# A change to a kernel

A Trainium2 kernel in raw Bass. Each change is traced through the code before it is run; then its result is given, and at the end why.

## The inputs

From the reference program:

~~~python
kernel_name = 'mk_seq_postln_d1_jaxref_r8_f0b19b'
~~~

The reference program's inputs, by name, type and shape:

~~~text
L0_attn_u: float32 [16, 256, 256]
L0_attn_W_in: float32 [256, 1288]
L0_attn_conv_w: float32 [4, 768]
L0_attn_conv_b: float32 [768]
L0_attn_dt_bias: float32 [8]
L0_attn_A_log: float32 [8]
L0_attn_D: float32 [8]
L0_attn_norm_scale: float32 [512]
L0_attn_W_out: float32 [512, 256]
L0_ffn_gate_W_packed: int32 [2048, 128]
L0_ffn_gate_scales: float32 [2048, 8]
L0_ffn_up_W_packed: int32 [2048, 128]
L0_ffn_up_scales: float32 [2048, 8]
L0_ffn_down_W_packed: int32 [256, 1024]
L0_ffn_down_scales: float32 [256, 64]
~~~

## The kernel

This version passes the check below. Parts that the changes do not touch are left out, as marked.

~~~python
from contextlib import ExitStack
import concourse.bass as bass
from concourse import mybir
ALU = mybir.AluOpType
ACT = mybir.ActivationFunctionType
F32 = mybir.dt.float32
F32R = mybir.dt.float32r
I32 = mybir.dt.int32
U16 = mybir.dt.uint16
BF16 = mybir.dt.bfloat16
P = 128
EPS = 1e-5
QUARTER_BITS = 124 << 7
USES = (["uT0", "uT1", "dt", "x4", "x5", "x0", "x1", "x2", "x3", "z0", "z1", "z2", "z3", "CB0", "XT0",
         "D0a", "D0b", "Y0", "XT1", "D1a", "D1b", "Y1", "Yoff0", "CB1", "gT0", "XT2", "D2a", "D2b",
         "op0", "gT1", "Y2", "XT3", "D3a", "D3b", "op1", "gT2", "Y3", "Yoff1", "op2", "gT3", "op3"])
CONV_ORDER = (4, 5, 0, 1, 2, 3)
SLOTS = [["uT"], ["dt", "x4", "x5"], ["x0", "x1"], ["x2", "x3"], ["z0", "z1"], ["z2", "z3"],
         ["CB0", "R0", "XT0"], ["D0"], ["R1", "Y0", "XT1"], ["D1"], ["R2", "Y1", "CB1", "gT0", "XT2"], ["D2"],
         ["R3", "op0", "gT1", "Y2", "XT3"], ["D3"], ["op1", "gT2", "Y3"], ["op2", "gT3"], ["op3", "ln1"]]
def stages(rest, slots=len(SLOTS)):
    order, at = [], 0
    for n, slot in enumerate(SLOTS):
        order += [(name, None) for name in slot]
        upto = min((n + 1) * len(rest) // slots, len(rest))
        order += [(None, r) for r in rest[at:upto]]
        at = upto
    return order
class Signal:
    def __init__(self, sem, per, base=0, step=1):
        self.sem, self.per, self.base, self.step = sem, per, base, step
    def at(self, group, k):
        return group * (self.per * self.step) + (self.base + k) * self.step
def wait(eng, signal, group, k):
    value = signal.at(group, k)
    if not isinstance(value, int) or value > 0:
        eng.wait_ge(signal.sem, value)
def mamba_ffn_kernel(nc, u, W_in, conv_w, conv_b, dt_bias, A_log, D, norm_scale, W_out,
                     gate_p, gate_s, up_p, up_s, down_p, down_s, out):
    BATCH, SEQ, DM = u.shape
    DI = norm_scale.shape[0]
    H = D.shape[0]
    HP = DI // H
    NIN = W_in.shape[1]
    FF = gate_p.shape[0]
    TOK = 512
    NT = TOK // P
    GROUPS = BATCH * SEQ // TOK
    KT = DM // P
    JT = DI // P
    CT = (NIN - H - DI) // P
    NF = FF // P
    UNITS = 12
# ... lines 54 to 57 left out
    with ExitStack() as ctx:
        def sb(name, shape, dt=F32):
            return ctx.enter_context(nc.sbuf_tensor(name, shape, dt))
        def sig(name, per, base=0, step=1):
            return Signal(ctx.enter_context(nc.semaphore(name)), per, base, step)
# ... lines 63 to 71 left out
        chan = sb("chan", [P, 34])
        dtb, a_neg, d_bc = sb("dtb", [P, H]), sb("a_neg", [P, H]), sb("d_bc", [P, H])
        half, eps, inv_di = sb("minus_half", [P, NT]), sb("eps", [P, NT]), sb("inv_di", [P, 1])
        g_sc, u_sc = sb("g_sc", [P, NF * 8]), sb("u_sc", [P, NF * 8])
        d_sc = sb("d_sc", [P, 2, 64])
        u_sb = sb("u_sb", [P, NT, DM])
        uT_hi, uT_lo = sb("uT_hi", [P, KT, TOK], F32R), sb("uT_lo", [P, KT, TOK], F32R)
        R_hi = uT_hi[:, :, :].rearrange("p k (h l) -> p (k h) l", l=P)
        R_lo = uT_lo[:, :, :].rearrange("p k (h l) -> p (k h) l", l=P)
        xbc = sb("xbc", [P, CT, TOK])
        zs = sb("zs", [P, NT, DI])
# ... lines 83 to 91 left out
        ssq, ms, rms_v, rms = (sb(name, [P, NT]) for name in ("ssq", "mean_square", "rms_v", "rms"))
        gT_hi, gT_lo = sb("gT_hi", [P, DI], F32R), sb("gT_lo", [P, DI], F32R)
        bn6, mv = sb("bn6", [P, NT, 6]), sb("mv", [P, NT, 2])
        lnv, lnr = sb("lnv", [P, NT]), sb("lnr", [P, NT])
# ... lines 96 to 100 left out
        fbn6, fmv = sb("fbn6", [P, NT, 6]), sb("fmv", [P, NT, 2])
        flnv, flnr = sb("flnv", [P, NT]), sb("flnr", [P, NT])
# ... lines 103 to 110 left out
        MB = [ctx.enter_context(nc.psum_tensor(f"mixer{b}", [P, 512], F32)) for b in range(4)]
        GB = ctx.enter_context(nc.psum_tensor("gate_bank", [P, 512], F32))
        UB = ctx.enter_context(nc.psum_tensor("up_bank", [P, 512], F32))
        OB = [ctx.enter_context(nc.psum_tensor(f"down{b}", [P, 512], F32)) for b in range(2)]
# ... lines 115 to 120 left out
        crt = sig("consts_rounded", 0)
        a_exp = sig("a_exp", 0)
        win_ok, wout_ok = sig("win_split", 0), sig("wout_split", 0)
# ... lines 124 to 129 left out
        wt_lo = sig("weights_lo", 0)
        u_in = sig("u_in", 1, step=16)
        uT_h, uT_l = sig("uT_hi_done", 2), sig("uT_lo_done", 2)
        dt_abs, dt_exp, dt_step = sig("dt_abs", 1), sig("dt_exp", 1), sig("dt_step", 18)
        dA_ok = sig("dA_split", 1)
        conv0, conv = sig("conv_first_tap", 6), sig("conv_taps", 18)
        xbc_ok, zs_ok = sig("xbc_ready", 6), sig("zs_ready", 4)
        R_ok, dec_ok, W_ok = sig("R_ready", 4), sig("decay_ready", 8), sig("W_ready", 4)
        cb_act, cb_ok = sig("cb_scalar_part", 2), sig("cb_ready", 2)
        x_ok, xt_ok = sig("xdt_ready", 4), sig("xtail_ready", 2)
        y_step = sig("y_step", 16)
        ssq_ok, rms_step = sig("ssq_ready", 4), sig("rms_step", 12)
        gT_h, gT_l = sig("gT_hi_done", 4), sig("gT_lo_done", 4)
        r_ok, ln_bn, ln_mv, ln_pow, h_ok = (sig("residual", 4), sig("ln_stats", 4), sig("ln_mean_var", 4),
                                            sig("ln_pow", 2), sig("h_ready", 4))
        G_ready, U_ready = sig("gate_ready", 17, UNITS), sig("up_ready", 17, UNITS)
        hres_ok = sig("h_res_ready", 1, step=16)
        hT_h, hT_l = sig("hT_hi_done", 2), sig("hT_lo_done", 2)
        gelu_ok, inter_ok = sig("gelu_ready", 16), sig("inter_ready", 16)
        in_h, in_l, down_ok = sig("inter_hi", 16), sig("inter_lo", 16), sig("down_done", 16)
        o_sum, o_bn, o_mv, o_pow, o_ok = (sig("out_residual", 4), sig("out_stats", 4), sig("out_mean_var", 4),
                                          sig("out_pow", 2), sig("out_ready", 4))
        stored = sig("stored", 1, step=16)
        def bank(use):
            return MB[USES.index(use) % 4]
        def ready(use):
            n = USES.index(use)
            return bank_ready[n % 4], n // 4 + 1
        def wait_ready(eng, use, g):
            s, k = ready(use)
            wait(eng, s, g, k)
# ... lines 161 to 169 left out
        def wait_bank(eng, use, g):
            n = USES.index(use)
            if n >= 4:
                s, k = read_by[USES[n - 4]]
                wait(eng, s, g, k)
            else:
                s, k = read_by[USES[n::4][-1]]
                wait(eng, s, g - 1, k)
        def f32(ap):
            return ap.bitcast(F32)
        ffn_items = [("F1", 0)] + [("unit", n) for n in range(NF)] + [("down", NF - 1), ("final", 0)]
        prep_items = [("prep", n) for n in range(UNITS)]
        def prep_dst(n, a):
            kind, i = n // 4, n % 4
            if kind < 2:
                return [w[:, a, i * 512:(i + 1) * 512].rearrange("p (q m) -> p q m", q=4)
                        for w in ((wg_hi, wg_lo), (wu_hi, wu_lo))[kind]]
            t0 = 8 * (i % 2) + a
            return [w[:, t0:t0 + 7:2, (i // 2) * P:(i // 2 + 1) * P] for w in (wd_hi, wd_lo)]
        block = ctx.enter_context(nc.Block())
        @block.sync
        def _(sp):
            sp.dma_start(rows[0:24, :], conv_w.rearrange("i (c p) -> (i c) p", p=P)).then_inc(const_in.sem, 16)
            sp.dma_start(rows[24:30, :], conv_b.rearrange("(c p) -> c p", p=P)).then_inc(const_in.sem, 16)
            sp.dma_start(rows[30:34, :], norm_scale.rearrange("(c p) -> c p", p=P)).then_inc(const_in.sem, 16)
            sp.dma_start(dtb[:, :], dt_bias.partition_broadcast(P)).then_inc(const_in.sem, 16)
            sp.dma_start(a_neg[:, :], A_log.partition_broadcast(P)).then_inc(const_in.sem, 16)
            sp.dma_start(d_bc[:, :], D.partition_broadcast(P)).then_inc(const_in.sem, 16)
            sp.dma_start(u_sb[:, :, :], u_v[0]).then_inc(u_in.sem, 16)
            sp.dma_start(win_raw, W_in.rearrange("(k p) n -> p k n", p=P)).then_inc(win_in.sem, 16)
            for sc, src in ((g_sc, gate_s), (u_sc, up_s)):
                sp.dma_start(sc[:, :].rearrange("p (b c) -> p b c", b=NF // 2),
                             src.rearrange("(b p a) c -> p b (a c)", p=P, a=2)).then_inc(const_in.sem, 16)
            sp.dma_start(d_sc[:, :, :], down_s.rearrange("(t p) b -> p t b", p=P)).then_inc(const_in.sem, 16)
            def load_codes(n):
                if n >= 2:
                    wait(sp, cstep, 0, 8 * (n - 1))
                kind, i = n // 4, n % 4
                if kind < 2:
                    src = (gate_p, up_p)[kind].rearrange("(b p a) j -> p b (a j)", p=P, a=2)[:, 2 * i:2 * i + 2, :]
                    dst = raw[:, n % 2, :].rearrange("p (b j) -> p b j", b=2)
                else:
                    src = down_p.rearrange("(t p) j -> p t j", p=P)[:, i // 2, (i % 2) * 512:(i % 2) * 512 + 512]
                    dst = raw[:, n % 2, :]
                sp.dma_start(dst, src).then_inc(codes_in[n % 2].sem, 16)
            load_codes(0)
            load_codes(1)
            sp.dma_start(wout_raw, W_out.rearrange("(j p) d -> p j d", p=P)).then_inc(wout_in.sem, 16)
            for n in range(2, UNITS):
                load_codes(n)
            def wait_for(*rises):
                values = [s.at(g, k) for s, g, k in rises]
                values = [v if isinstance(v, int) else sp.to_reg(v) for v in values]
                sp.wait_ge(win_in.sem, 16)
                for (s, _, _), v in zip(rises, values):
                    sp.wait_ge(s.sem, v)
            def load_u(g):
                wait_for((r_ok, g - 1, 4))
                sp.dma_start(u_sb[:, :, :], u_v[g]).then_inc(u_in.sem, 16)
            def store(f):
                wait_for((o_ok, f, 4))
                sp.dma_start(out_v[f], h_res[:, :, :]).then_inc(stored.sem, 16)
            def keep_h(f):
                wait_for((h_ok, f, 4), *([(stored, f, 0)] if not isinstance(f, int) or f > 0 else []))
                sp.dma_start(h_res[:, :, :], h_sb[:, :, :]).then_inc(hres_ok.sem, 16)
            load_u(1)
            keep_h(0)
            with sp.Fori(1, GROUPS - 1) as g:
                load_u(g + 1)
                store(g - 1)
                keep_h(g)
            store(GROUPS - 2)
            keep_h(GROUPS - 1)
            store(GROUPS - 1)
            wait(sp, stored, GROUPS - 1, 1)
        @block.tensor
        def _(pe):
            def mm3(dst, left, right, first, last):
                (lh, ll), (rh, rl) = left, right
                nc.tensor.matmul(dst, lh, rh, start=first, stop=False, skip_group_check=True)
                nc.tensor.matmul(dst, lh, rl, start=False, stop=False, skip_group_check=True)
                return nc.tensor.matmul(dst, ll, rh, start=False, stop=last, skip_group_check=True)
            def mixer(name, g):
                kind, i = name.rstrip("0123456789"), name[-1]
                i = int(i) if i.isdigit() else 0
                if kind == "uT":
                    wait(pe, u_in, g, 1)
                    for k in range(KT):
# ... lines 258 to 346 left out
            def down(n, f):
                wait(pe, in_l, f, n + 1)
                for t in range(NT):
                    mm = mm3(OB[t // 2][:, (t % 2) * DM:(t % 2 + 1) * DM],
                             [x[:, n % 2, t * P:(t + 1) * P] for x in (in_hi, in_lo)],
                             [w[:, n, :] for w in (wd_hi, wd_lo)], n == 0 and t % 2 == 0, n == NF - 1)
                mm.then_inc(down_ok.sem, 1)
            def ffn(kind, n, f):
                if kind == "F1":
                    wait(pe, h_ok, f, 4)
                    for k, (b, done) in enumerate(((GB, G_ready), (UB, U_ready))):
                        for t in range(NT):
                            mm = nc.tensor.transpose(b[:, t * P:(t + 1) * P], h_sb[:, t, k::2], ident[:, :])
                        mm.then_inc(done.sem, 1)
                elif kind == "unit":
                    if n == 0:
                        wait(pe, hT_l, f, 2)
                    for wh, wl, b, done, read in ((wg_hi, wg_lo, GB, G_ready, gelu_ok),
                                                  (wu_hi, wu_lo, UB, U_ready, inter_ok)):
                        if n:
                            wait(pe, read, f, n)
                        for k in range(KT):
                            mm = mm3(b[:, :], [w[:, k, n * P:(n + 1) * P] for w in (wh, wl)],
                                     [x[:, k, :] for x in (hT_hi, hT_lo)], k == 0, k == KT - 1)
                        mm.then_inc(done.sem, 1)
                    if n:
                        down(n - 1, f)
                elif kind == "down":
                    down(n, f)
            def prep(n):
                wait(pe, deq, 0, 2 * n + 2)
                for a, (b, done) in enumerate(((GB, G_ready), (UB, U_ready))):
                    if n:
                        pe.wait_ge(wt_lo.sem, 2 * n - 1 + a)
                    for q in range(4):
                        mm = nc.tensor.transpose(b[:, q * P:(q + 1) * P], wdq[:, a, q * P:(q + 1) * P], ident[:, :])
                    mm.then_inc(done.sem, 1)
            pe.wait_ge(consts.sem, 5)
            pe.wait_ge(const_in.sem, 16 * 9)
            nc.tensor.transpose(MB[0][:, 0:34], rows, ident[0:34, 0:34]).then_inc(bank_ready[0].sem, 1)
            pe.wait_ge(crt.sem, 3)
            for name, item in stages(prep_items, 12):
                if name:
                    if name == "dt":
                        pe.wait_ge(win_ok.sem, 2)
                    if name == "CB0":
                        pe.wait_ge(crt.sem, 4)
                    if name == "op0":
                        pe.wait_ge(wout_ok.sem, 1)
                    if name[0] != "R":
                        mixer(name, 0)
                else:
                    prep(item[1])
            pe.wait_ge(wt_lo.sem, 2 * UNITS)
            with pe.Fori(1, GROUPS) as g:
                for name, item in stages(ffn_items):
                    if name:
                        if name[0] != "R":
                            mixer(name, g)
                    else:
                        ffn(*item, g - 1)
            for item in ffn_items:
                ffn(*item, GROUPS - 1)
        @block.scalar
        def _(act):
            def silu(n, g):
                c = CONV_ORDER[n]
                wait(act, conv, g, 3 * n + 3)
                nc.scalar.activation(xbc[:, c, :], xbc[:, c, :], ACT.Silu).then_inc(xbc_ok.sem, 1)
            def mixer(name, g):
                kind, i = name.rstrip("0123456789"), name[-1]
                i = int(i) if i.isdigit() else 0
                if kind == "uT":
                    wait_ready(act, "D3b", g - 1)
                    for k in range(KT):
                        wait_ready(act, f"uT{k}", g)
                        nc.scalar.activation(uT_hi[:, k, :], bank(f"uT{k}")[:, :], ACT.Copy).then_inc(uT_h.sem, 1)
                elif kind == "dt":
                    wait(act, dt_abs, g, 1)
                    nc.scalar.activation(dte[:, :], dta[:, :], ACT.Exp, scale=-1.0).then_inc(dt_exp.sem, 1)
                elif kind == "x":
                    n = CONV_ORDER.index(i)
                    wait_ready(act, f"x{i}", g)
                    wait_ready(act, "XT3", g - 1)
                    nc.scalar.activation(xbc[:, i, :], bank(f"x{i}")[:, :], ACT.Identity,
                                         bias=chan[:, 24 + i:25 + i],
                                         scale=chan[:, 18 + i:19 + i]).then_inc(conv0.sem, 1)
                    if n:
                        silu(n - 1, g)
                elif kind == "z":
                    if i == 0:
                        silu(CT - 1, g)
                    wait_ready(act, f"z{i}", g)
                    wait_ready(act, f"gT{i}", g - 1)
                    wait(act, ssq_ok, g - 1, i + 1)
                    nc.scalar.activation(zs[:, i, :], bank(f"z{i}")[:, :], ACT.Silu).then_inc(zs_ok.sem, 1)
                elif kind == "CB":
                    wait_ready(act, f"CB{i}", g)
                    if i:
                        wait_ready(act, "Yoff0", g)
                    else:
                        wait_ready(act, "Yoff1", g - 1)
                    nc.scalar.activation(cb[:, 1, :], bank(f"CB{i}")[:, P:2 * P], ACT.Copy)
                    nc.scalar.activation(e2[:, i, :], bank(f"CB{i}")[:, 3 * P:3 * P + H],
                                         ACT.Exp).then_inc(cb_act.sem, 1)
                elif kind == "D":
                    if i:
                        wait_ready(act, f"Y{i - 1}", g)
                    else:
                        wait_ready(act, "Y3", g - 1)
                    for n, use in enumerate((f"D{i}a", f"D{i}b")):
                        wait_ready(act, use, g)
                        nc.scalar.activation(dec[:, 4 * n:4 * n + 4, :],
                                             bank(use)[:, :].rearrange("p (h l) -> p h l", h=4),
                                             ACT.Exp).then_inc(dec_ok.sem, 1)
                elif kind == "gT":
                    wait(act, y_step, g, (3, 8, 11, 16)[i])
                    nc.scalar.activation(y[:, i % 2, :], zs[:, i, :], ACT.Square,
                                         accum_out=ssq[:, i:i + 1]).then_inc(ssq_ok.sem, 1)
                    wait_ready(act, f"gT{i}", g)
                    if i:
                        wait_ready(act, f"op{i - 1}", g)
                    else:
                        wait_ready(act, "op3", g - 1)
                    nc.scalar.activation(gT_hi[:, :], bank(f"gT{i}")[:, :], ACT.Copy).then_inc(gT_h.sem, 1)
            def inter_hi(n, f):
                wait(act, inter_ok, f, n + 1)
                if n >= 2:
                    wait(act, down_ok, f, n - 1)
                nc.scalar.activation(in_hi[:, n % 2, :], act_sb[:, n % 2, :], ACT.Copy).then_inc(in_h.sem, 1)
            def ffn(kind, n, f):
                if kind == "F1":
                    for k, (b, done) in enumerate(((GB, G_ready), (UB, U_ready))):
                        wait(act, done, f, 1)
                        nc.scalar.activation(hT_hi[:, k, :], b[:, :], ACT.Copy).then_inc(hT_h.sem, 1)
                elif kind == "unit":
                    if n:
                        inter_hi(n - 1, f)
                    wait(act, G_ready, f, n + 2)
                    if n >= 2:
                        wait(act, in_l, f, n - 1)
                    nc.scalar.activation(act_sb[:, n % 2, :], GB[:, :], ACT.Gelu_apprx_tanh).then_inc(gelu_ok.sem, 1)
                elif kind == "down":
                    inter_hi(n, f)
            def prep(n):
                for a, (b, done) in enumerate(((GB, G_ready), (UB, U_ready))):
                    act.wait_ge(done.sem, n + 1)
                    dst, _ = prep_dst(n, a)
                    nc.scalar.activation(dst, b[:, :].rearrange("p (q m) -> p q m", q=4),
                                         ACT.Copy).then_inc(wt_hi.sem, 1)
            act.wait_ge(const_in.sem, 16 * 9)
            nc.scalar.activation(a_neg[:, :], a_neg[:, :], ACT.Exp).then_inc(a_exp.sem, 1)
            act.wait_ge(win_in.sem, 16)
            for k in range(KT):
                nc.scalar.activation(win_hi[:, k, :], win_raw[:, k, :], ACT.Copy).then_inc(win_top.sem, 1)
            act.wait_ge(wsc.sem, 4)
            nc.scalar.activation(wout_hi[:, :, :], wout_raw, ACT.Copy).then_inc(wout_top.sem, 1)
            for name, item in stages(prep_items, 12):
                if name:
                    if name == "x4":
                        act.wait_ge(crt.sem, 4)
                        act.wait_ge(win_ok.sem, 2)
                    if name == "z0":
                        act.wait_ge(wout_ok.sem, 1)
                    mixer(name, 0)
                else:
                    prep(item[1])
            with act.Fori(1, GROUPS) as g:
                for name, item in stages(ffn_items):
                    if name:
                        mixer(name, g)
                    else:
                        ffn(*item, g - 1)
            for item in ffn_items:
                ffn(*item, GROUPS - 1)
        @block.vector
        def _(dve):
            tt, ts, stt = nc.vector.tensor_tensor, nc.vector.tensor_scalar, nc.vector.scalar_tensor_tensor
            def head(ap):
                return ap.rearrange("p (h c) -> p h c", h=H)
            def mixer(name, g):
                kind, i = name.rstrip("0123456789"), name[-1]
                i = int(i) if i.isdigit() else 0
                if kind == "uT":
                    for k in range(KT):
                        wait(dve, uT_h, g, k + 1)
# ... lines 533 to 536 left out
                    def link(ins):
                        n[0] += 1
                        ins.then_inc(dt_step.sem, 1)
                        wait(dve, dt_step, g, n[0])
# ... lines 541 to 570 left out
                                  ALU.mult, ALU.add)
                        ins.then_inc(conv.sem, 1)
                        wait(dve, conv, g, 3 * n + d)
                elif kind == "CB":
                    wait(dve, cb_act, g, i + 1)
                    tt(cb[:, 0, :], bank(f"CB{i}")[:, 0:P], tri[:, :], ALU.mult)
                    tt(cb[:, 2, :], bank(f"CB{i}")[:, 2 * P:3 * P], tri[:, :], ALU.mult).then_inc(cb_ok.sem, 1)
                elif kind == "XT":
                    use = f"XT{i}"
# ... lines 580 to 640 left out
            def inter_lo(n, f):
                wait(dve, in_h, f, n + 1)
                tt(in_lo[:, n % 2, :], act_sb[:, n % 2, :], f32(in_hi[:, n % 2, :]), ALU.subtract)\
                    .then_inc(in_l.sem, 1)
            def ffn(kind, n, f):
                if kind == "F1":
                    for k, b in enumerate((GB, UB)):
                        wait(dve, hT_h, f, k + 1)
                        tt(hT_lo[:, k, :], b[:, :], f32(hT_hi[:, k, :]), ALU.subtract).then_inc(hT_l.sem, 1)
                elif kind == "unit":
                    if n:
                        inter_lo(n - 1, f)
                    wait(dve, gelu_ok, f, n + 1)
                    wait(dve, U_ready, f, n + 2)
                    tt(act_sb[:, n % 2, :], UB[:, :], act_sb[:, n % 2, :], ALU.mult).then_inc(inter_ok.sem, 1)
                elif kind == "down":
                    inter_lo(n, f)
                elif kind == "final":
                    wait(dve, down_ok, f, NF)
                    wait(dve, hres_ok, f, 1)
                    for t in range(NT):
                        tt(h_res[:, t, :], OB[t // 2][:, (t % 2) * DM:(t % 2 + 1) * DM], h_res[:, t, :],
                           ALU.add).then_inc(o_sum.sem, 1)
                    norm(h_res, fbn6, fmv, flnr, (o_sum, o_bn, o_mv, o_pow, o_ok), f)
            def prep(n):
                src = raw16[:, n % 2, :]
                c2 = code.rearrange("p a j -> p (a j)")
                o2 = other.rearrange("p a j -> p (a j)")
                s0 = 8 * n
                dve.wait_ge(codes_in[n % 2].sem, 16 * (n // 2 + 1))
                if n:
                    wait(dve, deq, 0, 2 * n)
                ts(code[:, 0, :], src, 7, 6, ALU.bitwise_and, ALU.logical_shift_left).then_inc(cstep.sem, 1)
                ts(code[:, 1, :], src, 0x70, 2, ALU.bitwise_and, ALU.logical_shift_left).then_inc(cstep.sem, 1)
                wait(dve, cstep, 0, s0 + 2)
                ts(c2, c2, QUARTER_BITS, None, ALU.bitwise_or).then_inc(cstep.sem, 1)
                wait(dve, cstep, 0, s0 + 3)
                ts(o2.bitcast(BF16), c2.bitcast(BF16), 2.0, -0.25, ALU.mult, ALU.add).then_inc(cstep.sem, 1)
                wait(dve, cstep, 0, s0 + 4)
                tt(c2.bitcast(BF16), c2.bitcast(BF16), o2.bitcast(BF16), ALU.min).then_inc(cstep.sem, 1)
                wait(dve, cstep, 0, s0 + 5)
                ts(other[:, 0, :], src, 8, 12, ALU.bitwise_and, ALU.logical_shift_left).then_inc(cstep.sem, 1)
                ts(other[:, 1, :], src, 0x80, 8, ALU.bitwise_and, ALU.logical_shift_left).then_inc(cstep.sem, 1)
                wait(dve, cstep, 0, s0 + 7)
                tt(c2, c2, o2, ALU.bitwise_or).then_inc(cstep.sem, 1)
                for a, b in enumerate((GB, UB)):
                    dve.wait_ge(wt_hi.sem, 2 * n + a + 1)
                    hi, lo = prep_dst(n, a)
                    tt(lo, b[:, :].rearrange("p (q m) -> p q m", q=4), f32(hi), ALU.subtract)\
                        .then_inc(wt_lo.sem, 1)
            dve.wait_ge(consts.sem, 5)
            nc.vector.tensor_copy(tri_r[:, :], tri[:, :]).then_inc(crt.sem, 1)
            ts(after_r[:, :], tri[:, :], -1.0, 1.0, ALU.mult, ALU.add).then_inc(crt.sem, 1)
            dve.wait_ge(bank_ready[0].sem, 1)
            nc.vector.tensor_copy(chan[:, :], MB[0][:, 0:34]).then_inc(crt.sem, 1)
            dve.wait_ge(crt.sem, 3)
            dve.wait_ge(a_exp.sem, 1)
            ts(a_neg[:, :], a_neg[:, :], -1.0, None, ALU.mult).then_inc(crt.sem, 1)
            dve.wait_ge(wout_in.sem, 16)
            for j in range(JT):
                ts(wout_raw[:, j, :], wout_raw[:, j, :], chan[:, 30 + j:31 + j], None, ALU.mult)\
                    .then_inc(wsc.sem, 1)
            for k in range(KT):
                dve.wait_ge(win_top.sem, k + 1)
                tt(win_lo[:, k, :], win_raw[:, k, :], f32(win_hi[:, k, :]), ALU.subtract).then_inc(win_ok.sem, 1)
            dve.wait_ge(wout_top.sem, 1)
            tt(wout_lo[:, :, :], wout_raw, f32(wout_hi[:, :, :]), ALU.subtract).then_inc(wout_ok.sem, 1)
            for name, item in stages(prep_items, 12):
                if name:
                    if name == "op0":
                        wait(dve, U_ready, -1, 17)
                    mixer(name, 0)
                else:
                    prep(item[1])
            with dve.Fori(1, GROUPS) as g:
                for name, item in stages(ffn_items):
                    if name:
                        mixer(name, g)
                    else:
                        ffn(*item, g - 1)
            for item in ffn_items:
                ffn(*item, GROUPS - 1)
        @block.gpsimd
        def _(pool):
            tt, ts = nc.gpsimd.tensor_tensor, nc.gpsimd.tensor_scalar
            def rsqrt(dst, tmp, var, signal, g, k, n):
                tt(tmp, var, eps[:, 0:n], ALU.add).then_inc(signal.sem, 1)
                wait(pool, signal, g, k)
                tt(dst, tmp, half[:, 0:n], ALU.pow).then_inc(signal.sem, 1)
            def mixer(name, g):
                kind, i = name.rstrip("0123456789"), name[-1]
                i = int(i) if i.isdigit() else 0
                if kind == "R":
                    if i:
                        wait_ready(pool, f"D{i - 1}b", g)
                    else:
                        wait_ready(pool, "z3", g)
                    wait(pool, dA_ok, g, 1)
                    mask = tri[:, :].unsqueeze(1).to_broadcast([P, H, P])
                    for R, step in ((R_hi, dA_hi), (R_lo, dA_lo)):
                        ins = tt(R, mask, f32(step[:, i, :]).unsqueeze(2).to_broadcast([P, H, P]), ALU.mult)
                    ins.then_inc(R_ok.sem, 1)
                elif kind == "gT":
                    wait(pool, ssq_ok, g, i + 1)
                    tt(ms[:, i:i + 1], ssq[:, i:i + 1], inv_di[:, :], ALU.mult).then_inc(rms_step.sem, 1)
                    wait(pool, rms_step, g, 3 * i + 1)
                    rsqrt(rms[:, i:i + 1], rms_v[:, i:i + 1], ms[:, i:i + 1], rms_step, g, 3 * i + 2, 1)
                elif kind == "ln":
                    wait(pool, ln_mv, g, 4)
                    rsqrt(lnr[:, :], lnv[:, :], mv[:, :, 1], ln_pow, g, 1, NT)
            def ffn(kind, n, f):
                if kind == "final":
                    wait(pool, o_mv, f, 4)
                    rsqrt(flnr[:, :], flnv[:, :], fmv[:, :, 1], o_pow, f, 1, NT)
            def prep(n):
                sc = (g_sc[:, (n % 4) * 32:(n % 4 + 1) * 32], u_sc[:, (n % 4) * 32:(n % 4 + 1) * 32],
                      d_sc[:, (n % 4) // 2, (n % 2) * 32:(n % 2 + 1) * 32])[n // 4]
                wait(pool, cstep, 0, 8 * n + 8)
                if n:
                    pool.wait_ge(U_ready.sem, n)
                for a in range(2):
                    tt(wdq[:, a, :].rearrange("p (b k) -> p b k", b=32),
                       code[:, a, :].bitcast(BF16).rearrange("p (b k) -> p b k", b=32),
                       sc.unsqueeze(2).to_broadcast([P, 32, 16]), ALU.mult).then_inc(deq.sem, 1)
            nc.gpsimd.memset(ident[:, :], 0.0).then_inc(consts.sem, 1)
            nc.gpsimd.memset(tri[:, :], 1.0).then_inc(consts.sem, 1)
            nc.gpsimd.memset(half[:, :], -0.5)
            nc.gpsimd.memset(eps[:, :], EPS)
            nc.gpsimd.memset(inv_di[:, :], 1.0 / DI).then_inc(consts.sem, 1)
            pool.wait_ge(consts.sem, 3)
            nc.gpsimd.affine_select(out=ident[:, :], in_=ident[:, :], compare_op=ALU.not_equal, fill=1.0, base=0,
                                    pattern=[[-1, P]], channel_multiplier=1).then_inc(consts.sem, 1)
            nc.gpsimd.affine_select(out=tri[:, :], in_=tri[:, :], compare_op=ALU.is_ge, fill=0.0, base=0,
                                    pattern=[[1, P]], channel_multiplier=-1).then_inc(consts.sem, 1)
            pool.wait_ge(consts.sem, 5)
            pool.wait_ge(const_in.sem, 16 * 9)
            for sc in (g_sc[:, :], u_sc[:, :], d_sc[:, :, :]):
                ts(sc, sc, 4.0, None, ALU.mult).then_inc(quad.sem, 1)
            pool.wait_ge(quad.sem, 3)
            for name, item in stages(prep_items, 12):
                if name:
                    mixer(name, 0)
                else:
                    prep(item[1])
            with pool.Fori(1, GROUPS) as g:
                for name, item in stages(ffn_items):
                    if name:
                        mixer(name, g)
                    else:
                        ffn(*item, g - 1)
            for item in ffn_items:
                ffn(*item, GROUPS - 1)
_INS = ["L0_attn_u", "L0_attn_W_in", "L0_attn_conv_w", "L0_attn_conv_b", "L0_attn_dt_bias", "L0_attn_A_log",
        "L0_attn_D", "L0_attn_norm_scale", "L0_attn_W_out", "L0_ffn_gate_W_packed", "L0_ffn_gate_scales",
        "L0_ffn_up_W_packed", "L0_ffn_up_scales", "L0_ffn_down_W_packed", "L0_ffn_down_scales"]
_OUTS = [((16, 256, 256), "float32")]
def kernel(**inputs):
# ... lines 798 to 803 left out
    for name in _INS:
        a = _np.ascontiguousarray(inputs[name])
        arrays[f"in_{name}_dram"] = a
        args.append(nc.dram_tensor(f"in_{name}_dram", a.shape, _mybir.dt.from_np(a.dtype), kind="ExternalInput").ap())
    for i, (shape, dtype) in enumerate(_OUTS):
        dt = _mybir.dt.from_np(_np.dtype(dtype))
        args.append(nc.dram_tensor(f"out_{i}_dram", shape, dt, kind="ExternalOutput").ap())
# ... lines 811 to 815 left out
~~~

## The check

Each version is built for the chip and then run in the instruction-level simulator with its race detector on. The run must end, and the outputs must be finite and agree with the reference within bounds. A version can fail by a data race, a semaphore race, a deadlock, NaN or inf, wrong values, a read of memory that it has not written, or a refusal by the build. The simulator fills memory that was never written with NaN and refuses most reads of bytes that still belong to an earlier tile.

## Change 1, to the kernel above

~~~diff
--- before.py
+++ after.py
@@ -15,17 +15,21 @@
          "D0a", "D0b", "Y0", "XT1", "D1a", "D1b", "Y1", "Yoff0", "CB1", "gT0", "XT2", "D2a", "D2b",
          "op0", "gT1", "Y2", "XT3", "D3a", "D3b", "op1", "gT2", "Y3", "Yoff1", "op2", "gT3", "op3"])
 CONV_ORDER = (4, 5, 0, 1, 2, 3)
-SLOTS = [["uT"], ["dt", "x4", "x5"], ["x0", "x1"], ["x2", "x3"], ["z0", "z1"], ["z2", "z3"],
-         ["CB0", "R0", "XT0"], ["D0"], ["R1", "Y0", "XT1"], ["D1"], ["R2", "Y1", "CB1", "gT0", "XT2"], ["D2"],
+SLOTS = [["dt", "x4", "x5"], ["x0", "x1"], ["x2", "x3"], ["z0", "z1"], ["z2", "z3"], ["CB0", "R0", "XT0"],
+         ["D0"], ["R1", "Y0", "XT1"], ["D1"], ["R2", "Y1", "CB1", "gT0", "XT2"], ["D2"],
          ["R3", "op0", "gT1", "Y2", "XT3"], ["D3"], ["op1", "gT2", "Y3"], ["op2", "gT3"], ["op3", "ln1"]]
-def stages(rest, slots=len(SLOTS)):
+BEFORE_H = [n for n, slot in enumerate(SLOTS) if "op0" in slot][0]
+def stages(kind, count, slots):
     order, at = [], 0
     for n, slot in enumerate(SLOTS):
-        order += [(name, None) for name in slot]
-        upto = min((n + 1) * len(rest) // slots, len(rest))
-        order += [(None, r) for r in rest[at:upto]]
+        order += [("mixer", name) for name in slot]
+        upto = min((n + 1) * count // slots, count)
+        order += [(kind, r) for r in range(at, upto)]
         at = upto
     return order
+def split_name(name):
+    kind = name.rstrip("0123456789")
+    return kind, int(name[len(kind):] or 0)
 class Signal:
     def __init__(self, sem, per, base=0, step=1):
         self.sem, self.per, self.base, self.step = sem, per, base, step
@@ -72,6 +76,7 @@
         chan = sb("chan", [P, 34])
         dtb, a_neg, d_bc = sb("dtb", [P, H]), sb("a_neg", [P, H]), sb("d_bc", [P, H])
         half, eps, inv_di = sb("minus_half", [P, NT]), sb("eps", [P, NT]), sb("inv_di", [P, 1])
+        eps4 = sb("eps4", [P, 1])
         g_sc, u_sc = sb("g_sc", [P, NF * 8]), sb("u_sc", [P, NF * 8])
         d_sc = sb("d_sc", [P, 2, 64])
         u_sb = sb("u_sb", [P, NT, DM])
@@ -133,6 +138,7 @@
         dt_abs, dt_exp, dt_step = sig("dt_abs", 1), sig("dt_exp", 1), sig("dt_step", 18)
         dA_ok = sig("dA_split", 1)
         conv0, conv = sig("conv_first_tap", 6), sig("conv_taps", 18)
+        x_tanh, z_tanh = sig("x_tanh", 6), sig("z_tanh", 4)
         xbc_ok, zs_ok = sig("xbc_ready", 6), sig("zs_ready", 4)
         R_ok, dec_ok, W_ok = sig("R_ready", 4), sig("decay_ready", 8), sig("W_ready", 4)
         cb_act, cb_ok = sig("cb_scalar_part", 2), sig("cb_ready", 2)
@@ -177,8 +183,28 @@
                 wait(eng, s, g - 1, k)
         def f32(ap):
             return ap.bitcast(F32)
-        ffn_items = [("F1", 0)] + [("unit", n) for n in range(NF)] + [("down", NF - 1), ("final", 0)]
-        prep_items = [("prep", n) for n in range(UNITS)]
+        def run(g, last, mixer, ffn, prep=None):
+            for kind, item in stages(*(("prep", UNITS, BEFORE_H) if prep else ("unit", NF, len(SLOTS)))):
+                if kind == "mixer":
+                    mixer(item, g)
+                elif kind == "prep":
+                    prep(item)
+                else:
+                    ffn(kind, item, g - 1)
+            if not last:
+                mixer("uT", g + 1)
+            if not prep:
+                ffn("down", NF - 2, g - 1)
+            ffn("F1", 0, g)
+            if not prep:
+                ffn("down", NF - 1, g - 1)
+                ffn("final", 0, g - 1)
+        def run_end(ffn):
+            for n in range(NF):
+                ffn("unit", n, GROUPS - 1)
+            for n in (NF - 2, NF - 1):
+                ffn("down", n, GROUPS - 1)
+            ffn("final", 0, GROUPS - 1)
         def prep_dst(n, a):
             kind, i = n // 4, n % 4
             if kind < 2:
@@ -250,8 +276,7 @@
                 nc.tensor.matmul(dst, lh, rl, start=False, stop=False, skip_group_check=True)
                 return nc.tensor.matmul(dst, ll, rh, start=False, stop=last, skip_group_check=True)
             def mixer(name, g):
-                kind, i = name.rstrip("0123456789"), name[-1]
-                i = int(i) if i.isdigit() else 0
+                kind, i = split_name(name)
                 if kind == "uT":
                     wait(pe, u_in, g, 1)
                     for k in range(KT):
@@ -354,6 +379,11 @@
             def ffn(kind, n, f):
                 if kind == "F1":
                     wait(pe, h_ok, f, 4)
+                    if isinstance(f, int) and f == 0:
+                        pe.wait_ge(wt_lo.sem, 2 * UNITS)
+                    else:
+                        wait(pe, gelu_ok, f - 1, NF)
+                        wait(pe, inter_ok, f - 1, NF)
                     for k, (b, done) in enumerate(((GB, G_ready), (UB, U_ready))):
                         for t in range(NT):
                             mm = nc.tensor.transpose(b[:, t * P:(t + 1) * P], h_sb[:, t, k::2], ident[:, :])
@@ -369,10 +399,18 @@
                             mm = mm3(b[:, :], [w[:, k, n * P:(n + 1) * P] for w in (wh, wl)],
                                      [x[:, k, :] for x in (hT_hi, hT_lo)], k == 0, k == KT - 1)
                         mm.then_inc(done.sem, 1)
-                    if n:
-                        down(n - 1, f)
+                    if n >= 2:
+                        down(n - 2, f)
                 elif kind == "down":
                     down(n, f)
+            def first_mixer(name, g):
+                if name == "dt":
+                    pe.wait_ge(win_ok.sem, 2)
+                if name == "CB0":
+                    pe.wait_ge(crt.sem, 5)
+                if name == "op0":
+                    pe.wait_ge(wout_ok.sem, 1)
+                mixer(name, g)
             def prep(n):
                 wait(pe, deq, 0, 2 * n + 2)
                 for a, (b, done) in enumerate(((GB, G_ready), (UB, U_ready))):
@@ -384,38 +422,24 @@
             pe.wait_ge(consts.sem, 5)
             pe.wait_ge(const_in.sem, 16 * 9)
             nc.tensor.transpose(MB[0][:, 0:34], rows, ident[0:34, 0:34]).then_inc(bank_ready[0].sem, 1)
-            pe.wait_ge(crt.sem, 3)
-            for name, item in stages(prep_items, 12):
-                if name:
-                    if name == "dt":
-                        pe.wait_ge(win_ok.sem, 2)
-                    if name == "CB0":
-                        pe.wait_ge(crt.sem, 4)
-                    if name == "op0":
-                        pe.wait_ge(wout_ok.sem, 1)
-                    if name[0] != "R":
-                        mixer(name, 0)
-                else:
-                    prep(item[1])
-            pe.wait_ge(wt_lo.sem, 2 * UNITS)
-            with pe.Fori(1, GROUPS) as g:
-                for name, item in stages(ffn_items):
-                    if name:
-                        if name[0] != "R":
-                            mixer(name, g)
-                    else:
-                        ffn(*item, g - 1)
-            for item in ffn_items:
-                ffn(*item, GROUPS - 1)
+            pe.wait_ge(crt.sem, 4)
+            mixer("uT", 0)
+            run(0, False, first_mixer, ffn, prep)
+            with pe.Fori(1, GROUPS - 1) as g:
+                run(g, False, mixer, ffn)
+            run(GROUPS - 1, True, mixer, ffn)
+            run_end(ffn)
         @block.scalar
         def _(act):
-            def silu(n, g):
+            def tanh(n, g):
                 c = CONV_ORDER[n]
                 wait(act, conv, g, 3 * n + 3)
-                nc.scalar.activation(xbc[:, c, :], xbc[:, c, :], ACT.Silu).then_inc(xbc_ok.sem, 1)
+                wait(act, ssq_ok, g - 1, NT)
+                if n >= 2:
+                    wait(act, xbc_ok, g, n - 1)
+                nc.scalar.activation(y[:, n % 2, :], xbc[:, c, :], ACT.Tanh).then_inc(x_tanh.sem, 1)
             def mixer(name, g):
-                kind, i = name.rstrip("0123456789"), name[-1]
-                i = int(i) if i.isdigit() else 0
+                kind, i = split_name(name)
                 if kind == "uT":
                     wait_ready(act, "D3b", g - 1)
                     for k in range(KT):
@@ -432,14 +456,15 @@
                                          bias=chan[:, 24 + i:25 + i],
                                          scale=chan[:, 18 + i:19 + i]).then_inc(conv0.sem, 1)
                     if n:
-                        silu(n - 1, g)
+                        tanh(n - 1, g)
                 elif kind == "z":
                     if i == 0:
-                        silu(CT - 1, g)
+                        tanh(CT - 1, g)
                     wait_ready(act, f"z{i}", g)
                     wait_ready(act, f"gT{i}", g - 1)
                     wait(act, ssq_ok, g - 1, i + 1)
-                    nc.scalar.activation(zs[:, i, :], bank(f"z{i}")[:, :], ACT.Silu).then_inc(zs_ok.sem, 1)
+                    nc.scalar.activation(zs[:, i, :], bank(f"z{i}")[:, :], ACT.Tanh, scale=0.5)\
+                        .then_inc(z_tanh.sem, 1)
                 elif kind == "CB":
                     wait_ready(act, f"CB{i}", g)
                     if i:
@@ -486,7 +511,7 @@
                     if n >= 2:
                         wait(act, in_l, f, n - 1)
                     nc.scalar.activation(act_sb[:, n % 2, :], GB[:, :], ACT.Gelu_apprx_tanh).then_inc(gelu_ok.sem, 1)
-                elif kind == "down":
+                elif kind == "down" and n == NF - 1:
                     inter_hi(n, f)
             def prep(n):
                 for a, (b, done) in enumerate(((GB, G_ready), (UB, U_ready))):
@@ -494,6 +519,13 @@
                     dst, _ = prep_dst(n, a)
                     nc.scalar.activation(dst, b[:, :].rearrange("p (q m) -> p q m", q=4),
                                          ACT.Copy).then_inc(wt_hi.sem, 1)
+            def first_mixer(name, g):
+                if name == "x4":
+                    act.wait_ge(crt.sem, 5)
+                    act.wait_ge(win_ok.sem, 2)
+                if name == "z0":
+                    act.wait_ge(wout_ok.sem, 1)
+                mixer(name, g)
             act.wait_ge(const_in.sem, 16 * 9)
             nc.scalar.activation(a_neg[:, :], a_neg[:, :], ACT.Exp).then_inc(a_exp.sem, 1)
             act.wait_ge(win_in.sem, 16)
@@ -501,32 +533,23 @@
                 nc.scalar.activation(win_hi[:, k, :], win_raw[:, k, :], ACT.Copy).then_inc(win_top.sem, 1)
             act.wait_ge(wsc.sem, 4)
             nc.scalar.activation(wout_hi[:, :, :], wout_raw, ACT.Copy).then_inc(wout_top.sem, 1)
-            for name, item in stages(prep_items, 12):
-                if name:
-                    if name == "x4":
-                        act.wait_ge(crt.sem, 4)
-                        act.wait_ge(win_ok.sem, 2)
-                    if name == "z0":
-                        act.wait_ge(wout_ok.sem, 1)
-                    mixer(name, 0)
-                else:
-                    prep(item[1])
-            with act.Fori(1, GROUPS) as g:
-                for name, item in stages(ffn_items):
-                    if name:
-                        mixer(name, g)
-                    else:
-                        ffn(*item, g - 1)
-            for item in ffn_items:
-                ffn(*item, GROUPS - 1)
+            mixer("uT", 0)
+            run(0, False, first_mixer, ffn, prep)
+            with act.Fori(1, GROUPS - 1) as g:
+                run(g, False, mixer, ffn)
+            run(GROUPS - 1, True, mixer, ffn)
+            run_end(ffn)
         @block.vector
         def _(dve):
             tt, ts, stt = nc.vector.tensor_tensor, nc.vector.tensor_scalar, nc.vector.scalar_tensor_tensor
             def head(ap):
                 return ap.rearrange("p (h c) -> p h c", h=H)
+            def silu(n, g):
+                c = CONV_ORDER[n]
+                wait(dve, x_tanh, g, n + 1)
+                stt(xbc[:, c, :], y[:, n % 2, :], 1.0, xbc[:, c, :], ALU.add, ALU.mult).then_inc(xbc_ok.sem, 1)
             def mixer(name, g):
-                kind, i = name.rstrip("0123456789"), name[-1]
-                i = int(i) if i.isdigit() else 0
+                kind, i = split_name(name)
                 if kind == "uT":
                     for k in range(KT):
                         wait(dve, uT_h, g, k + 1)
@@ -571,6 +594,14 @@
                                   ALU.mult, ALU.add)
                         ins.then_inc(conv.sem, 1)
                         wait(dve, conv, g, 3 * n + d)
+                    if n:
+                        silu(n - 1, g)
+                elif kind == "z":
+                    if i == 0:
+                        silu(CT - 1, g)
+                    wait(dve, z_tanh, g, i + 1)
+                    stt(zs[:, i, :], zs[:, i, :], 1.0, bank(f"z{i}")[:, :], ALU.add, ALU.mult)\
+                        .then_inc(zs_ok.sem, 1)
                 elif kind == "CB":
                     wait(dve, cb_act, g, i + 1)
                     tt(cb[:, 0, :], bank(f"CB{i}")[:, 0:P], tri[:, :], ALU.mult)
@@ -653,7 +684,7 @@
                     wait(dve, gelu_ok, f, n + 1)
                     wait(dve, U_ready, f, n + 2)
                     tt(act_sb[:, n % 2, :], UB[:, :], act_sb[:, n % 2, :], ALU.mult).then_inc(inter_ok.sem, 1)
-                elif kind == "down":
+                elif kind == "down" and n == NF - 1:
                     inter_lo(n, f)
                 elif kind == "final":
                     wait(dve, down_ok, f, NF)
@@ -688,12 +719,17 @@
                     hi, lo = prep_dst(n, a)
                     tt(lo, b[:, :].rearrange("p (q m) -> p q m", q=4), f32(hi), ALU.subtract)\
                         .then_inc(wt_lo.sem, 1)
+            def first_mixer(name, g):
+                if name == "op0":
+                    dve.wait_ge(U_ready.sem, UNITS)
+                mixer(name, g)
             dve.wait_ge(consts.sem, 5)
             nc.vector.tensor_copy(tri_r[:, :], tri[:, :]).then_inc(crt.sem, 1)
             ts(after_r[:, :], tri[:, :], -1.0, 1.0, ALU.mult, ALU.add).then_inc(crt.sem, 1)
             dve.wait_ge(bank_ready[0].sem, 1)
-            nc.vector.tensor_copy(chan[:, :], MB[0][:, 0:34]).then_inc(crt.sem, 1)
-            dve.wait_ge(crt.sem, 3)
+            ts(chan[:, 0:30], MB[0][:, 0:30], 0.5, None, ALU.mult).then_inc(crt.sem, 1)
+            nc.vector.tensor_copy(chan[:, 30:34], MB[0][:, 30:34]).then_inc(crt.sem, 1)
+            dve.wait_ge(crt.sem, 4)
             dve.wait_ge(a_exp.sem, 1)
             ts(a_neg[:, :], a_neg[:, :], -1.0, None, ALU.mult).then_inc(crt.sem, 1)
             dve.wait_ge(wout_in.sem, 16)
@@ -705,31 +741,21 @@
                 tt(win_lo[:, k, :], win_raw[:, k, :], f32(win_hi[:, k, :]), ALU.subtract).then_inc(win_ok.sem, 1)
             dve.wait_ge(wout_top.sem, 1)
             tt(wout_lo[:, :, :], wout_raw, f32(wout_hi[:, :, :]), ALU.subtract).then_inc(wout_ok.sem, 1)
-            for name, item in stages(prep_items, 12):
-                if name:
-                    if name == "op0":
-                        wait(dve, U_ready, -1, 17)
-                    mixer(name, 0)
-                else:
-                    prep(item[1])
-            with dve.Fori(1, GROUPS) as g:
-                for name, item in stages(ffn_items):
-                    if name:
-                        mixer(name, g)
-                    else:
-                        ffn(*item, g - 1)
-            for item in ffn_items:
-                ffn(*item, GROUPS - 1)
+            mixer("uT", 0)
+            run(0, False, first_mixer, ffn, prep)
+            with dve.Fori(1, GROUPS - 1) as g:
+                run(g, False, mixer, ffn)
+            run(GROUPS - 1, True, mixer, ffn)
+            run_end(ffn)
         @block.gpsimd
         def _(pool):
             tt, ts = nc.gpsimd.tensor_tensor, nc.gpsimd.tensor_scalar
-            def rsqrt(dst, tmp, var, signal, g, k, n):
-                tt(tmp, var, eps[:, 0:n], ALU.add).then_inc(signal.sem, 1)
+            def rsqrt(dst, tmp, var, least, signal, g, k, n):
+                tt(tmp, var, least, ALU.add).then_inc(signal.sem, 1)
                 wait(pool, signal, g, k)
                 tt(dst, tmp, half[:, 0:n], ALU.pow).then_inc(signal.sem, 1)
             def mixer(name, g):
-                kind, i = name.rstrip("0123456789"), name[-1]
-                i = int(i) if i.isdigit() else 0
+                kind, i = split_name(name)
                 if kind == "R":
                     if i:
                         wait_ready(pool, f"D{i - 1}b", g)
@@ -744,14 +770,15 @@
                     wait(pool, ssq_ok, g, i + 1)
                     tt(ms[:, i:i + 1], ssq[:, i:i + 1], inv_di[:, :], ALU.mult).then_inc(rms_step.sem, 1)
                     wait(pool, rms_step, g, 3 * i + 1)
-                    rsqrt(rms[:, i:i + 1], rms_v[:, i:i + 1], ms[:, i:i + 1], rms_step, g, 3 * i + 2, 1)
+                    rsqrt(rms[:, i:i + 1], rms_v[:, i:i + 1], ms[:, i:i + 1], eps4[:, :], rms_step, g,
+                          3 * i + 2, 1)
                 elif kind == "ln":
                     wait(pool, ln_mv, g, 4)
-                    rsqrt(lnr[:, :], lnv[:, :], mv[:, :, 1], ln_pow, g, 1, NT)
+                    rsqrt(lnr[:, :], lnv[:, :], mv[:, :, 1], eps[:, :], ln_pow, g, 1, NT)
             def ffn(kind, n, f):
                 if kind == "final":
                     wait(pool, o_mv, f, 4)
-                    rsqrt(flnr[:, :], flnv[:, :], fmv[:, :, 1], o_pow, f, 1, NT)
+                    rsqrt(flnr[:, :], flnv[:, :], fmv[:, :, 1], eps[:, :], o_pow, f, 1, NT)
             def prep(n):
                 sc = (g_sc[:, (n % 4) * 32:(n % 4 + 1) * 32], u_sc[:, (n % 4) * 32:(n % 4 + 1) * 32],
                       d_sc[:, (n % 4) // 2, (n % 2) * 32:(n % 2 + 1) * 32])[n // 4]
@@ -766,6 +793,7 @@
             nc.gpsimd.memset(tri[:, :], 1.0).then_inc(consts.sem, 1)
             nc.gpsimd.memset(half[:, :], -0.5)
             nc.gpsimd.memset(eps[:, :], EPS)
+            nc.gpsimd.memset(eps4[:, :], 4 * EPS)
             nc.gpsimd.memset(inv_di[:, :], 1.0 / DI).then_inc(consts.sem, 1)
             pool.wait_ge(consts.sem, 3)
             nc.gpsimd.affine_select(out=ident[:, :], in_=ident[:, :], compare_op=ALU.not_equal, fill=1.0, base=0,
@@ -777,19 +805,11 @@
             for sc in (g_sc[:, :], u_sc[:, :], d_sc[:, :, :]):
                 ts(sc, sc, 4.0, None, ALU.mult).then_inc(quad.sem, 1)
             pool.wait_ge(quad.sem, 3)
-            for name, item in stages(prep_items, 12):
-                if name:
-                    mixer(name, 0)
-                else:
-                    prep(item[1])
-            with pool.Fori(1, GROUPS) as g:
-                for name, item in stages(ffn_items):
-                    if name:
-                        mixer(name, g)
-                    else:
-                        ffn(*item, g - 1)
-            for item in ffn_items:
-                ffn(*item, GROUPS - 1)
+            run(0, False, mixer, ffn, prep)
+            with pool.Fori(1, GROUPS - 1) as g:
+                run(g, False, mixer, ffn)
+            run(GROUPS - 1, True, mixer, ffn)
+            run_end(ffn)
 _INS = ["L0_attn_u", "L0_attn_W_in", "L0_attn_conv_w", "L0_attn_conv_b", "L0_attn_dt_bias", "L0_attn_A_log",
         "L0_attn_D", "L0_attn_norm_scale", "L0_attn_W_out", "L0_ffn_gate_W_packed", "L0_ffn_gate_scales",
         "L0_ffn_up_W_packed", "L0_ffn_up_scales", "L0_ffn_down_W_packed", "L0_ffn_down_scales"]
~~~

### Trace

1. Hunks in order.
   - SLOTS loses `["uT"]` (17 slots become 16). BEFORE_H, a new `stages` and `split_name` appear.
   - `eps4` [P,1] and semaphores `x_tanh` (6), `z_tanh` (4) are added.
   - `run`/`run_end` replace the item lists. uT(g+1) and F1(g) move to the end of run(g).
   - PE: F1 waits change, down lags by two units, the `crt` counts change, the R filter goes.
   - Scalar: Silu becomes Tanh into `y` or `zs`, and inter_hi for "down" runs only at n == NF-1.
   - Vector: `silu` for x, a new z stage, halved `chan`, `U_ready` wait 12 at op0.
   - Pool: `rsqrt` takes `least`; `eps4` memset.
   - All engines: Fori(1, GROUPS-1), then a peeled last run.

2. Stage lists. GROUPS = 16*256/512 = 8, NF = 16, UNITS = 12. "op0" is in slot 11, so BEFORE_H = 11. Units: (n+1)*16//16 gives one per slot. Preps: (n+1)*12//11 gives 1..10 for n = 0..9 and 12 at n = 10, so all twelve preps are placed before op0. `split_name("uT")` gives int(0), and "ln1" gives ("ln", 1). The loop covers g = 1..6, the peeled run covers 7, and run 0 comes first. Every F1(0..7) and every unit group 0..7 is issued once, in the same order on each engine.

3. Arithmetic. silu(x) = (x/2)(1 + tanh(x/2)). Columns 0:30 of `chan` hold taps and bias, all halved, so xbc holds x/2 and Tanh needs no scale. `(y + 1.0) * xbc` is silu(x). For z, `scale=0.5` followed by `(zs + 1) * bank` gives 2*silu(z). The gated value is doubled and its mean square is 4 times larger; with 4*EPS the power -0.5 gives half the former rms factor. The product is the old one. Columns 30:34, the norm scale, are copied unhalved. The values hold.

4. `crt` counts. Vector increments: tri_r 1, after_r 2, chan[0:30] 3, chan[30:34] 4, a_neg 5. PE waits 4 before uT0 overwrites MB[0], so both reads of that bank are over. CB0 and x4 wait 5. Vector waits 4 before using chan 30+j. Each former threshold has moved by one.

5. Is the use of `y` as tanh scratch a race? Previous users in group g-1 end with the Square of gT3, which waited for y_step 16. `wait(act, ssq_ok, g - 1, NT)` covers that; at g = 0 the value is -4+4 = 0 and is skipped. Within the group tanh(n) writes y[n%2] after `wait(act, xbc_ok, g, n - 1)`: for n = 2 that is 1, silu(0) done; for n = 5 it is 4, silu(3) done. Vector silu(n) waits x_tanh n+1. Vector's next write to `y`, in XT0, waits for PE's XT0, which PE issues after its wait for `xbc_ok` 6, silu(5) done. Could `y` share bytes with start-up data (its declaration is left out)? Tanh(0) waits for conv 3, which Vector issues after its win_lo and wout_lo, so those raw weights have been used. Preps already ran alongside Y0 in the old order, so they cannot share `y`.

6. Can the x stage lock up? Scalar x_n issues conv0(n+1), then tanh(n-1), waiting conv 3n. Vector x_n takes its three taps after conv0, then silu(n-1) waits x_tanh n. Tanh(5) and silu(5) sit in z0 on both. Each needs only earlier work: for n = 3, tanh(2) needs xbc_ok 1, signalled in Vector's x_1. There is no cycle.

7. z banks. Scalar reads bank z{i} and increments z_tanh; Vector waits `z_tanh, g, i + 1`, then reads the same bank, so the two reads are ordered. Is the bank freed too early? `read_by` is left out; the natural entry is zs_ok, now incremented after the later of the two reads. The Vector operands are one SBUF and one PSUM, which the Trainium skill's PSUM page permits. For xbc and zs the signals now rise on Vector alone.

8. uT(g+1) at the end of run(g). PE waits u_in(g+1). SP's load_u(g+1) waits only r_ok(g,4), already signalled by op3; store(g-1) comes after it on SP, so there is no circle with final(g-1). uT0 is index 0 and reuses the bank of op3 (40); uT1 reuses that of Yoff1 (37); `wait_bank` takes group (g+1)-1 = g. Scalar waits D3b(g) ready before overwriting uT_hi, hence the last read of the R alias is over. R0(g+1) waits z3(g+1).

9. F1(g) on PE writes GB and UB after units of f-1. It waits gelu_ok(f-1,16) and inter_ok(f-1,16), both last readers. For f = 0, wt_lo 24 is the last prep reader. G_ready counts: base 12, F1(0) makes 13, unit 0 makes 14 = at(0,2), F1(1) makes 30 = at(1,1). hT_hi is written after G_ready(f,1), behind unit 15 of f-1 in PE's program-order completion. h_ok(g,4) comes from ln1, which Vector issues before its unit 15.

10. Downs. Units 2..15 issue down 0..13, then 14, F1, 15. down(n) waits in_l n+1: Vector's inter_lo(14) is in unit 15 and inter_lo(15) in "down" 15. inter_hi(n) waits down_ok n-1, that is down(n-2), issued in PE unit n; PE unit n needs only gelu_ok n and inter_ok n from unit n-1. That closes n = 2 and n = 15 alike.
    Buffers across groups: inter_hi(0,f) and gelu(0,f) follow G_ready/U_ready(f,2), which PE raises after down(15,f-1). OB is restarted by down(0,f) after in_l(f,1), which Vector issues after final(f-1). run_end issues units, 14, 15 and final, matching on all engines.

11. h_sb and h_res. op0(g+1) rewriting h_sb follows Vector's own F1(g) wait on hT_h 2, thus PE's reads. keep_h(g)'s DMA read must be covered by a line in the left-out Vector code, whose relative order with final(g-1) has not moved. final(g-1) waits hres_ok(g-1,1), needing store(g-2) only. The new op0 wait, U_ready 12, equals the old at(-1,17) = -17+12+17 = 12.

12. PE now calls mixer("R0"). The PE mixer body is partly left out. "ln1", which is likewise no bank use, went through it before, so an unmatched kind appears to fall through. Some risk stays here.

13. Pool: the `eps4` memset precedes the inv_di memset that raises consts to 3, and the same cores later read it in their own partitions. Its shape [P,1] fits `ms[:, i:i+1]`; the others pass eps[:, :] of [P,4]. Pool gets uT(g+1) and does nothing for it.

14. Weighing: no printed line shows a fault. The riskiest new access is Tanh writing `y`, closed by `wait(act, ssq_ok, g - 1, NT)` together with `wait(act, xbc_ok, g, n - 1)`. The remaining doubt lies in left-out lines: `read_by` for z, and the PE mixer on "R". The forecast is a pass.

Verdict before the run: it passes the check (chance of passing: 84 in 100).

### Result

The version passed the check.

## Why change 1 passed

A near version deadlocked:

~~~text
DeadlockException: Deadlock detected!
simulate(): machine quiescent with 7 timeline(s) still parked — deadlock:
  Core 0: DVE waits for PE, PE waits for PL, PL waits for DVE.
  The program has branches, so an instruction said to be still to come may never run.
  Core 0: DVE is stuck at I-3814 (EventSemaphore, just before kernel.py:653): up_ready (Sem153) is 8 and must be >= 12. PE I-467 (Matmult, kernel.py:419) would add 1, but comes 8 instructions after I-458, where PE is stuck; 54 more instructions would add to it.
[cut]
~~~

From that version to this one:

~~~diff
--- before.py
+++ after.py
@@ -19,9 +19,10 @@
          ["D0"], ["R1", "Y0", "XT1"], ["D1"], ["R2", "Y1", "CB1", "gT0", "XT2"], ["D2"],
          ["R3", "op0", "gT1", "Y2", "XT3"], ["D3"], ["op1", "gT2", "Y3"], ["op2", "gT3"], ["op3", "ln1"]]
-def stages(kind, count):
+BEFORE_H = [n for n, slot in enumerate(SLOTS) if "op0" in slot][0]
+def stages(kind, count, slots):
     order, at = [], 0
     for n, slot in enumerate(SLOTS):
         order += [("mixer", name) for name in slot]
-        upto = (n + 1) * count // len(SLOTS)
+        upto = min((n + 1) * count // slots, count)
         order += [(kind, r) for r in range(at, upto)]
         at = upto
@@ -184,5 +185,5 @@
             return ap.bitcast(F32)
         def run(g, last, mixer, ffn, prep=None):
-            for kind, item in stages(*(("prep", UNITS) if prep else ("unit", NF))):
+            for kind, item in stages(*(("prep", UNITS, BEFORE_H) if prep else ("unit", NF, len(SLOTS)))):
                 if kind == "mixer":
                     mixer(item, g)
~~~

The place most easily broken is the first run's order of preps and "op0" on Vector. `first_mixer` waits there with `dve.wait_ge(U_ready.sem, UNITS)`, that is 12, and each PE prep adds one to `up_ready`. Vector is in order, so all twelve preps must stand before op0 in its stream.

"op0" is in slot 11, so `BEFORE_H` is 11. With `upto = min((n + 1) * count // slots, count)`, slot 10 ends at 11*12//11 = 12 preps.

The near version divided by `len(SLOTS)`, 16, giving 11*12//16 = 8. Its message says `up_ready` "is 8 and must be >= 12". The message gives the ring DVE, PE, PL. From the code, the ninth prep closes it. PE waits for `deq` 18, likely at I-458. Pool waits for `cstep` 72. Vector would raise `cstep` in prep(8), which it issues only after op0.

The deciding rule comes from the code and the message: a wait cannot be met by work that depends on instructions behind it in the same stream. The kernel before the change also kept it: 17 slots, op0 in slot 12, divisor 12, so twelve preps were placed by slot 11.

On a chip. No chip run of this version is shown, and a pass in the simulator leaves that open.

The trace in hindsight. Step 2 decided it (twelve preps before op0) with step 11 (the wait is 12), though the trace never joined them into the ring and ranked `y` as riskiest.

Step 8, "waits only r_ok(g,4)": `wait_for` also waits for `win_in` 16. Step 10, "needs only gelu_ok n and inter_ok n": for n >= 2, PE unit n also waits for `in_l` n-1, raised in Vector's unit n-1. Step 11, "needing store(g-2) only": `keep_h(g-1)` also waits for `h_ok(g-1,4)`, behind `load_u(g)` and its `r_ok(g-1,4)`. All are harmless.

Steps 7, 11 and 12 leaned on left-out lines (`read_by`, the h_sb guard, PE's "R"); the pass settles these for the simulator only.

To carry over. When a slot list is shortened or a spreading divisor changed, recount how many items each in-order engine issues before any stage that waits for all of them.
